# Adapter-plus-MoE FFN kernel: first weight chunk split across ScalarE and VectorE, and top-2 gating, exponentials and hw transposes done once per pair of tiles

A Trainium2 kernel in raw Bass, reviewed for correctness before it was run.

## The reference

~~~python
import numpy as np
import jax
import jax.numpy as jnp
def _softmax(x, axis=-1):
    return jax.nn.softmax(x, axis=axis)
def _gelu(x):
    return jax.nn.gelu(x, approximate=True)
def _silu(x):
    return jax.nn.silu(x)
def _sigmoid(x):
    return jax.nn.sigmoid(x)
def _layernorm(x, axis=-1, eps=1e-05):
    m = jnp.mean(x, axis=axis, keepdims=True)
    v = jnp.var(x, axis=axis, keepdims=True)
    return (x - m) / jnp.sqrt(v + eps)
def _scatter_add(tgt, idx, src, axis=0):
    return tgt.at[idx].add(src)
def _segment_sum(src, seg, n):
    return jax.ops.segment_sum(src, seg, n)
kernel_name = 'mk_adaln_ffn_d1_seqx_r8_30df48'
def setup_inputs(seed: int=0):
    np.random.seed(seed)
    _w = jnp.asarray
    def _rec_inputs():
        import jax
        import jax.numpy as jnp
        _rk = jax.random.key(seed)
        x = -7.109e-05 + 0.9999 * jax.random.normal(jax.random.fold_in(_rk, 1), (8, 128, 512), jnp.float32)
        _lenS = 128 - jax.random.randint(jax.random.fold_in(_rk, 7), (8,), 0, max(1, 128 // 4) + 1, jnp.int32)
        _lenS2 = 128 - jax.random.randint(jax.random.fold_in(_rk, 8), (8,), 0, max(1, 128 // 4) + 1, jnp.int32)
        itok_B_0_15 = jax.random.randint(jax.random.fold_in(_rk, 11), (8,), 0, 16, jnp.int32)
        return (x, itok_B_0_15)
    x, itok_B_0_15 = _rec_inputs()
    def _L0_cond_setup():
        import jax, jax.numpy as jnp
        import numpy as np
        SCALING = 16.0 / 16
        key = jax.random.key(seed)
        k1, k2, k3, k4, k5 = jax.random.split(key, 5)
        B, S, D_IN, D_OUT, R, N_ADPT = (8, 256, 512, 512, 16, 16)
        x = jax.random.normal(k1, (B, S, D_IN), dtype=jnp.float32)
        adapter_indices = jax.random.randint(k2, (B,), 0, N_ADPT, dtype=jnp.int32)
        W = jax.random.normal(k3, (D_IN, D_OUT), dtype=jnp.float32) * 0.02
        lora_A = jax.random.normal(k4, (N_ADPT, D_IN, R), dtype=jnp.float32) * 0.02
        lora_B = jax.random.normal(k5, (N_ADPT, R, D_OUT), dtype=jnp.float32) * 0.02
        return {'x': x, 'adapter_indices': adapter_indices, 'W': W, 'lora_A': lora_A, 'lora_B': lora_B}
    _L0_cond_all = _L0_cond_setup()
    _L0_cond_in = {k: v for k, v in _L0_cond_all.items() if k in ('W', 'lora_A', 'lora_B')}
    del _L0_cond_all
    def _L0_ffn_setup():
        import jax, jax.numpy as jnp
        import numpy as np
        BATCH, TOK, DIM, OUT = (4, 256, 512, 512)
        E, R, TOP_K = (8, 16, 2)
        SCALING = 16.0 / R
        key = jax.random.key(seed)
        ks = jax.random.split(key, 6)
        return {'x': jax.random.normal(ks[0], (BATCH, TOK, DIM), dtype=jnp.float32), 'W_base': jax.random.normal(ks[1], (OUT, DIM), dtype=jnp.float32) / np.sqrt(DIM), 'b_base': jax.random.normal(ks[2], (OUT,), dtype=jnp.float32) * 0.01, 'W_gate': jax.random.normal(ks[3], (E, DIM), dtype=jnp.float32) * 0.01, 'A': jax.random.normal(ks[4], (E, R, DIM), dtype=jnp.float32) / np.sqrt(DIM), 'B': jax.random.normal(ks[5], (OUT, OUT // OUT * R * 0 + R), dtype=jnp.float32)[None].repeat(E, 0) * 0.0 + jax.random.normal(ks[5], (E, OUT, R), dtype=jnp.float32) * 0.02}
    _L0_ffn_all = _L0_ffn_setup()
    _L0_ffn_in = {k: v for k, v in _L0_ffn_all.items() if k in ('W_base', 'b_base', 'W_gate', 'A', 'B')}
    del _L0_ffn_all
    return {'x': x, 'itok_B_0_15': itok_B_0_15, 'L0_cond_W': _L0_cond_in['W'], 'L0_cond_lora_A': _L0_cond_in['lora_A'], 'L0_cond_lora_B': _L0_cond_in['lora_B'], 'L0_ffn_W_base': _L0_ffn_in['W_base'], 'L0_ffn_b_base': _L0_ffn_in['b_base'], 'L0_ffn_W_gate': _L0_ffn_in['W_gate'], 'L0_ffn_A': _L0_ffn_in['A'], 'L0_ffn_B': _L0_ffn_in['B']}
def reference(x, itok_B_0_15, L0_cond_W, L0_cond_lora_A, L0_cond_lora_B, L0_ffn_W_base, L0_ffn_b_base, L0_ffn_W_gate, L0_ffn_A, L0_ffn_B):
    import jax
    import jax.numpy as jnp
    def _L0_cond_ref(x, adapter_indices, W, lora_A, lora_B):
        import jax, jax.numpy as jnp
        import numpy as np
        SCALING = 16.0 / 16
        base_out = jnp.einsum('bsi,io->bso', x, W)
        A = lora_A[adapter_indices]
        Bm = lora_B[adapter_indices]
        xr = jnp.einsum('bsi,bir->bsr', x, A)
        lora_out = jnp.einsum('bsr,bro->bso', xr, Bm)
        return base_out + lora_out * SCALING
    def _L0_ffn_ref(x, W_base, b_base, W_gate, A, B):
        import jax, jax.numpy as jnp
        import numpy as np
        BATCH, TOK, DIM, OUT = (4, 256, 512, 512)
        E, R, TOP_K = (8, 16, 2)
        SCALING = 16.0 / R
        result = jnp.einsum('bnd,od->bno', x, W_base) + b_base
        logits = jnp.einsum('bnd,ed->bne', x, W_gate)
        probs = jax.nn.softmax(logits.astype(jnp.float32), axis=-1)
        top_p, top_i = jax.lax.top_k(probs, TOP_K)
        top_p = top_p / jnp.sum(top_p, axis=-1, keepdims=True)
        top_p = top_p.astype(x.dtype)
        route_w = jnp.sum(jax.nn.one_hot(top_i, E, dtype=x.dtype) * top_p[..., None], axis=-2)
        h = jnp.einsum('bnd,erd->bner', x, A)
        hw = h * route_w[..., None]
        delta = jnp.einsum('bner,eor->bno', hw, B)
        return result + delta * SCALING
    x = x + _L0_ffn_ref(_L0_cond_ref(x, itok_B_0_15, L0_cond_W, L0_cond_lora_A, L0_cond_lora_B), L0_ffn_W_base, L0_ffn_b_base, L0_ffn_W_gate, L0_ffn_A, L0_ffn_B)
    return x
_drawn_inputs = setup_inputs
def setup_inputs(seed=0):
    import zlib
    import numpy as np
    out = dict(_drawn_inputs(seed))
    spreads = {}
    factors = {'L0_ffn_b_base': 6.242, 'L0_ffn_W_gate': 7.537}
    for name, (base, spread) in spreads.items():
        noise = np.random.default_rng([zlib.crc32(name.encode()), seed]).standard_normal(out[name].shape)
        drawn = base * np.exp(spread * noise) if base else spread * noise
        out[name] = jnp.asarray(drawn.astype(out[name].dtype))
    for name, factor in factors.items():
        out[name] = (out[name] * factor).astype(out[name].dtype)
    return out
~~~

## The kernel before

This version passed the check below.

~~~python
from contextlib import ExitStack
import concourse.bass as bass
from concourse import mybir
F32 = mybir.dt.float32
F32R = mybir.dt.float32r
U32 = mybir.dt.uint32
ALU = mybir.AluOpType
ACT = mybir.ActivationFunctionType
P = 128
NT = 8
D = 512
KC = D // P
R = 16
NA = 16
E = 8
ER = E * R
GH = E + ER
WIDE = GH + D
HALF = D // 2
LEFT = GH + HALF
OWN = R + LEFT
TOP = 2
PAIRS = NT // 2
Q = 64
ONES = 3 * R
ROWS = ONES + 2
COLS = Q + ROWS
FIRST = D - P
WARM_UPS = 24
X_EARLY = 4
DMA = 16
def adaln_ffn_kernel(nc, x_t, itok, fold_in, lora, ffn_b, bias, out):
    ctx = ExitStack()
    with ctx:
        def sb(name, shape, dt=F32):
            return ctx.enter_context(nc.sbuf_tensor(name, shape, dt))
        def sem(name):
            return ctx.enter_context(nc.semaphore(name))
        w_raw = sb("w_raw", [P, KC, D + WIDE])
        lora_raw = sb("lora_raw", [P, NT, 2 * KC * R])
        x_raw = sb("x_raw", [P, NT, KC, P])
        ffn_b_raw = sb("ffn_b_raw", [P, D])
        bias_raw = sb("bias_raw", [1, D])
        wt_hi = sb("wt_hi", [P, KC, D], F32R)
        wt_lo = sb("wt_lo", [P, KC, D], F32R)
        wg_hi = sb("wg_hi", [P, KC, WIDE], F32R)
        wg_lo = sb("wg_lo", [P, KC, WIDE], F32R)
        lb_hi = sb("lb_hi", [P, KC, 2, PAIRS, R], F32R)
        lb_lo = sb("lb_lo", [P, KC, 2, PAIRS, R], F32R)
        x_hi = sb("x_hi", [P, NT, KC, P], F32R)
        x_lo = sb("x_lo", [P, NT, KC, P], F32R)
        ffn_b_hi = sb("ffn_b_hi", [P, D], F32R)
        ffn_b_lo = sb("ffn_b_lo", [P, D], F32R)
        bias_hi = sb("bias_hi", [1, D], F32R)
        bias_lo = sb("bias_lo", [1, D], F32R)
        cl_hi = sb("cl_hi", [P, KC, OWN + R], F32R)
        cl_lo = sb("cl_lo", [P, KC, OWN + R], F32R)
        cr_hi = sb("cr_hi", [P, KC, HALF], F32R)
        cr_lo = sb("cr_lo", [P, KC, HALF], F32R)
        bw_hi = sb("bw_hi", [P, WIDE], F32R)
        bw_lo = sb("bw_lo", [P, WIDE], F32R)
        bw_rows = sb("bw_rows", [P, PAIRS, WIDE], F32R)
        xa_rows = sb("xa_rows", [P, 2, P])
        xa_t = sb("xa_t", [P, 2, P], F32R)
        top_val = sb("top_val", [P, 2, 8])
        top_idx = sb("top_idx", [P, 2, 8], U32)
        top_diff = sb("top_diff", [P, 2, TOP])
        top_exp = sb("top_exp", [P, 2, TOP])
        top_sum = sb("top_sum", [P, 2, 1])
        top_rcp = sb("top_rcp", [P, 2, 1])
        onehot = sb("onehot", [P, 2, TOP, E])
        weighted = sb("weighted", [P, 2, TOP, E])
        route = sb("route", [P, 2, E])
        hw = sb("hw", [P, 2, ER])
        hw_hi = sb("hw_hi", [P, 2, P], F32R)
        hw_lo = sb("hw_lo", [P, 2, P], F32R)
        y_out = sb("y_out", [P, NT, D])
        table_warm = sb("table_warm", [P, 1])
        ident = sb("ident", [P, P])
        expert_id = sb("expert_id", [P, E])
        bank = [ctx.enter_context(nc.psum_tensor(f"bank{i}", [P, 512], F32)) for i in range(8)]
        left_bank = bank[0:3] + bank[7:8]
        right_bank = bank[4:6]
        t1_bank, t2_bank = bank[3], bank[6]
        bwl_bank, bwr_bank = bank[6], bank[7]
        w_first_loaded = sem("w_first_loaded")
        wa_loaded = [sem(f"wa_loaded{m}") for m in range(KC)]
        wb_loaded = [sem(f"wb_loaded{m}") for m in range(KC)]
        x_loaded = [sem(f"x_loaded{t}") for t in range(NT)]
        lora_loaded, ffn_b_loaded, bias_loaded = sem("lora_loaded"), sem("ffn_b_loaded"), sem("bias_loaded")
        ident_zero, ident_ready, const_ready, pads_ready = (
            sem("ident_zero"), sem("ident_ready"), sem("const_ready"), sem("pads_ready"))
        w_hi_done, w_lo_done = sem("w_hi_done"), sem("w_lo_done")
        gh0_hi_done, gh0_lo_done = sem("gh0_hi_done"), sem("gh0_lo_done")
        lb_hi_done, lb_lo_done = sem("lb_hi_done"), sem("lb_lo_done")
        x_hi_done, x_lo_done = sem("x_hi_done"), sem("x_lo_done")
        ffn_b_hi_done, ffn_b_lo_done = sem("ffn_b_hi_done"), sem("ffn_b_lo_done")
        bias_hi_done, bias_lo_done = sem("bias_hi_done"), sem("bias_lo_done")
        cl_summed, cl_plus_i, cl_hi_done, cl_lo_done = sem("cl_summed"), sem("cl_plus_i"), sem("cl_hi_done"), sem("cl_lo_done")
        cr_summed, cr_plus_i, cr_hi_done, cr_lo_done = sem("cr_summed"), sem("cr_plus_i"), sem("cr_hi_done"), sem("cr_lo_done")
        bw_summed, bw_hi_done, bw_lo_done = sem("bw_summed"), sem("bw_hi_done"), sem("bw_lo_done")
        last_right_copied = sem("last_right_copied")
        bw_loaded = [sem(f"bw_loaded{q}") for q in range(PAIRS)]
        bias_rows_loaded = sem("bias_rows_loaded")
        la_hi_done, la_lo_done = sem("la_hi_done"), sem("la_lo_done")
        left_done, xa_hi_done, xa_done, t1_done, xa_t_done = (
            sem("left_done"), sem("xa_hi_done"), sem("xa_done"), sem("t1_done"), sem("xa_t_done"))
        lg_done, lz_done, gate_step, diff_done, exp_done, hw_done = (
            sem("lg_done"), sem("lz_done"), sem("gate_step"), sem("diff_done"), sem("exp_done"), sem("hw_done"))
        t2_done, hw_hi_done, hw_lo_done = sem("t2_done"), sem("hw_hi_done"), sem("hw_lo_done")
        zl_done, zr_done, yl_done, yr_done, out_stored = (
            sem("zl_done"), sem("zr_done"), sem("yl_done"), sem("yr_done"), sem("out_stored"))
        def raw_wt(m):
            return w_raw[:, m, 0:D]
        def raw_gh(m):
            return w_raw[:, m, D:D + GH]
        def wg_cols(m):
            return slice(GH, WIDE) if m == 0 else slice(0, WIDE)
        def raw_wg(m):
            return w_raw[:, m, D:][:, wg_cols(m)]
        def lb(t, h):
            return t[:, :, h]
        def raw_lb(h):
            return lora_raw[:, :, KC * R:].rearrange("p (q h) (c r) -> p h c q r", h=2, c=KC)[:, h]
        def raw_la(t):
            return lora_raw[:, t, 0:KC * R].rearrange("p (c r) -> p c r", c=KC)
        def own_rows(t):
            return slice(t % 2 * Q, t % 2 * Q + ROWS)
        def own_cols(t):
            return slice(0, OWN) if t % 2 == 0 else slice(R, R + OWN)
        def a_cols(t):
            return slice(0, R) if t % 2 == 0 else slice(OWN, OWN + R)
        def left(t):
            return left_bank[t % 4]
        def right(t):
            return right_bank[t % 2][:, 0:HALF]
        def fold_right(i):
            return bank[4 + i // 2][:, i % 2 * HALF:(i % 2 + 1) * HALF]
        GATE = slice(R, R + E)
        H = slice(R + E, R + GH)
        OUT_LEFT = slice(R + GH, OWN)
        LORA_LEFT = slice(R, OWN)
        block = ctx.enter_context(nc.Block())
        @block.sync
        def _(sp):
            sp.dma_start(w_raw[:, 0, FIRST:D + GH], fold_in[0, :, FIRST:D + GH]).then_inc(w_first_loaded, DMA)
            sp.dma_start(w_raw[:, 0, 0:FIRST], fold_in[0, :, 0:FIRST]).then_inc(wa_loaded[0], DMA)
            sp.dma_start(w_raw[:, 0, D + GH:], fold_in[0, :, D + GH:]).then_inc(wb_loaded[0], DMA)
            for m in range(1, KC):
                sp.dma_start(w_raw[:, m, 0:D + GH], fold_in[m, :, 0:D + GH]).then_inc(wa_loaded[m], DMA)
                sp.dma_start(w_raw[:, m, D + GH:], fold_in[m, :, D + GH:]).then_inc(wb_loaded[m], DMA)
            def load_x(t):
                sp.dma_start(x_raw[:, t], x_t[t]).then_inc(x_loaded[t], DMA)
            load_x(0)
            load_x(1)
            sp.dma_start(ffn_b_raw[:], ffn_b).then_inc(ffn_b_loaded, DMA)
            sp.dma_start(bias_raw[:], bias).then_inc(bias_loaded, DMA)
            sp.wait_ge(lora_loaded, NT * DMA)
            for t in range(2, NT):
                load_x(t)
            def spread(part, n, q, loaded):
                for h in range(2):
                    sp.dma_start(bw_rows[h * Q + n * R:h * Q + (n + 1) * R, q, :].bitcast(F32),
                                 part[h * Q + q * R:h * Q + (q + 1) * R, :].bitcast(F32)).then_inc(loaded, DMA)
            sp.wait_ge(pads_ready, 2)
            sp.wait_ge(bw_hi_done, 2)
            spread(bw_hi, 0, 0, bw_loaded[0])
            spread(bw_hi, 2, 0, bw_loaded[0])
            sp.wait_ge(bw_lo_done, 2)
            spread(bw_lo, 1, 0, bw_loaded[0])
            for q in range(1, PAIRS):
                spread(bw_hi, 0, q, bw_loaded[q])
                spread(bw_hi, 2, q, bw_loaded[q])
                spread(bw_lo, 1, q, bw_loaded[q])
            for t in range(NT - 1):
                sp.wait_ge(yl_done, t + 1)
                sp.wait_ge(yr_done, t + 1)
                sp.dma_start(out[t], y_out[:, t]).then_inc(out_stored, DMA)
            sp.wait_ge(last_right_copied, 1)
            sp.dma_start(out[NT - 1, :, HALF:], y_out[:, NT - 1, HALF:]).then_inc(out_stored, DMA)
            sp.wait_ge(out_stored, (NT + 1) * DMA)
        @block.gpsimd
        def _(pool):
            _, adapters = nc.values_load_multi_w_load_instructions(
                itok[0:1, :], engines=[mybir.EngineType.Pool], min_val=0, max_val=NA - 1)
            for b in range(NT):
                pool.dma_start(lora_raw[:, b, :], lora[bass.ds(adapters[b], 1), :, :].rearrange("a p c -> (a p) c")).then_inc(lora_loaded, DMA)
            nc.gpsimd.memset(ident[:], 0.0).then_inc(ident_zero, 1)
            pool.wait_ge(ident_zero, 1)
            nc.gpsimd.affine_select(out=ident[:], in_=ident[:], compare_op=ALU.not_equal, fill=1.0, base=0,
                                    pattern=[[-1, P]], channel_multiplier=1).then_inc(ident_ready, 1)
            nc.gpsimd.iota(expert_id[:], pattern=[[1, E]], base=0, channel_multiplier=0,
                           allow_small_or_imprecise_dtypes=True).then_inc(const_ready, 1)
            nc.gpsimd.memset(xa_rows[:], 0.0).then_inc(const_ready, 1)
            pool.wait_ge(const_ready, 2)
            for h in range(2):
                nc.gpsimd.memset(xa_rows[:, :, h * Q + ONES:h * Q + ROWS], 1.0).then_inc(const_ready, 1)
            pool.wait_ge(const_ready, 4)
            for h in range(2):
                nc.gpsimd.memset(bw_rows[h * Q + Q // 2:(h + 1) * Q, :, 0:GH].bitcast(F32), 0.0).then_inc(pads_ready, 1)
            pool.wait_ge(pads_ready, 2)
            pool.wait_ge(bias_loaded, DMA)
            nc.gpsimd.tensor_copy(bias_hi[:], bias_raw[:]).then_inc(bias_hi_done, 1)
            pool.wait_ge(bias_hi_done, 1)
            nc.gpsimd.tensor_tensor(bias_lo[:], bias_raw[:], bias_hi[:].bitcast(F32), ALU.subtract).then_inc(bias_lo_done, 1)
            pool.wait_ge(bias_lo_done, 1)
            for h in range(2):
                for n, part in enumerate((bias_hi, bias_lo)):
                    row = h * Q + ONES + n
                    pool.dma_start(bw_rows[row:row + 1, :, GH:].bitcast(F32),
                                   part[:].bitcast(F32).unsqueeze(1).broadcast_to([1, PAIRS, D])).then_inc(bias_rows_loaded, DMA)
            pool.wait_ge(lora_loaded, NT * DMA)
            for t in range(NT):
                if t >= 2:
                    pool.wait_ge(left_done, t - 1)
                nc.gpsimd.tensor_copy(cl_hi[:, :, a_cols(t)], raw_la(t)).then_inc(la_hi_done, 1)
                pool.wait_ge(la_hi_done, t + 1)
                nc.gpsimd.tensor_tensor(cl_lo[:, :, a_cols(t)], raw_la(t), cl_hi[:, :, a_cols(t)].bitcast(F32),
                                        ALU.subtract).then_inc(la_lo_done, 1)
                pool.wait_ge(la_lo_done, t + 1)
        @block.scalar
        def _(act):
            nc.scalar.activation(table_warm[:], nc.const_aps.tensor(0.0, [P, 1], F32), ACT.Exp)
            act.wait_ge(w_first_loaded, DMA)
            for m in range(KC):
                act.wait_ge(wa_loaded[m], DMA)
                nc.scalar.copy(wt_hi[:, m, :], raw_wt(m)).then_inc(w_hi_done, 1)
                act.wait_ge(wb_loaded[m], DMA)
                nc.scalar.copy(wg_hi[:, m, wg_cols(m)], raw_wg(m)).then_inc(w_hi_done, 1)
            nc.scalar.copy(wg_hi[:, 0, 0:GH], raw_gh(0)).then_inc(gh0_hi_done, 1)
            def split_x(t):
                act.wait_ge(x_loaded[t], DMA)
                nc.scalar.copy(x_hi[:, t], x_raw[:, t]).then_inc(x_hi_done, 1)
            split_x(0)
            split_x(1)
            act.wait_ge(lora_loaded, NT * DMA)
            for h in range(2):
                nc.scalar.copy(lb(lb_hi, h), raw_lb(h)).then_inc(lb_hi_done, 1)
            act.wait_ge(ffn_b_loaded, DMA)
            nc.scalar.copy(ffn_b_hi[:], ffn_b_raw[:]).then_inc(ffn_b_hi_done, 1)
            for i in range(KC):
                act.wait_ge(cl_summed, i + 1)
                if i < 2:
                    act.wait_ge(cl_plus_i, i + 1)
                nc.scalar.copy(cl_hi[:, i, LORA_LEFT], bank[i][:, 0:LEFT]).then_inc(cl_hi_done, 1)
            for n in range(2):
                act.wait_ge(cr_summed, n + 1)
                if n == 1:
                    act.wait_ge(cr_plus_i, 1)
                nc.scalar.copy(cr_hi[:, 2 * n:2 * n + 2, :].rearrange("p c n -> p (c n)"), bank[4 + n][:]).then_inc(cr_hi_done, 1)
            split_x(2)
            act.wait_ge(bw_summed, 1)
            nc.scalar.copy(bw_hi[:, 0:LEFT], bwl_bank[:, 0:LEFT]).then_inc(bw_hi_done, 1)
            nc.scalar.copy(bw_hi[:, LEFT:], bwr_bank[:, 0:HALF]).then_inc(bw_hi_done, 1)
            split_x(3)
            def copy_xa_t(q):
                act.wait_ge(t1_done, q + 1)
                if q >= 2:
                    act.wait_ge(lz_done, q - 1)
                nc.scalar.copy(xa_t[0:COLS, q % 2, :], t1_bank[0:COLS, 0:P]).then_inc(xa_t_done, 1)
            def exp_top(t):
                act.wait_ge(diff_done, t + 1)
                nc.scalar.activation(top_exp[:, t % 2], top_diff[:, t % 2], ACT.Exp,
                                     accum_out=top_sum[:, t % 2]).then_inc(exp_done, 1)
            def split_hw(t):
                act.wait_ge(t2_done, t + 1)
                if t >= 2:
                    act.wait_ge(zr_done, t - 1)
                nc.scalar.copy(hw_hi[:, t % 2, :], t2_bank[:, 0:P]).then_inc(hw_hi_done, 1)
            def copy_left(t):
                act.wait_ge(zl_done, t + 1)
                nc.scalar.copy(y_out[:, t, 0:HALF], left(t)[:, OUT_LEFT]).then_inc(yl_done, 1)
            def copy_right(t):
                act.wait_ge(zr_done, t + 1)
                nc.scalar.copy(y_out[:, t, HALF:], right(t)).then_inc(yr_done, 1)
            for q in range(PAIRS):
                t = 2 * q
                copy_xa_t(q)
                if q >= 1:
                    copy_left(t - 2)
                exp_top(t)
                if q >= 1:
                    copy_right(t - 2)
                    copy_left(t - 1)
                    copy_right(t - 1)
                exp_top(t + 1)
                if t + X_EARLY < NT:
                    split_x(t + X_EARLY)
                split_hw(t)
                if t + X_EARLY < NT:
                    split_x(t + X_EARLY + 1)
                split_hw(t + 1)
            copy_left(NT - 2)
            copy_right(NT - 2)
            copy_left(NT - 1)
            act.wait_ge(yl_done, NT)
            act.dma_start(out[NT - 1, :, 0:HALF], y_out[:, NT - 1, 0:HALF]).then_inc(out_stored, DMA)
        @block.vector
        def _(dve):
            def lo(out, raw, hi, done):
                nc.vector.tensor_tensor(out, raw, hi.bitcast(F32), ALU.subtract).then_inc(done, 1)
            for m in range(KC):
                dve.wait_ge(w_hi_done, 2 * m + 1)
                lo(wt_lo[:, m, :], raw_wt(m), wt_hi[:, m, :], w_lo_done)
                dve.wait_ge(w_hi_done, 2 * m + 2)
                lo(wg_lo[:, m, wg_cols(m)], raw_wg(m), wg_hi[:, m, wg_cols(m)], w_lo_done)
            dve.wait_ge(gh0_hi_done, 1)
            lo(wg_lo[:, 0, 0:GH], raw_gh(0), wg_hi[:, 0, 0:GH], gh0_lo_done)
            def split_x(t):
                dve.wait_ge(x_hi_done, t + 1)
                lo(x_lo[:, t], x_raw[:, t], x_hi[:, t], x_lo_done)
            split_x(0)
            split_x(1)
            for h in range(2):
                dve.wait_ge(lb_hi_done, h + 1)
                lo(lb(lb_lo, h), raw_lb(h), lb(lb_hi, h), lb_lo_done)
            dve.wait_ge(ffn_b_hi_done, 1)
            lo(ffn_b_lo[:], ffn_b_raw[:], ffn_b_hi[:], ffn_b_lo_done)
            def split_left(i):
                dve.wait_ge(cl_hi_done, i + 1)
                lo(cl_lo[:, i, LORA_LEFT], bank[i][:, 0:LEFT], cl_hi[:, i, LORA_LEFT], cl_lo_done)
            def split_right(n):
                dve.wait_ge(cr_hi_done, n + 1)
                lo(cr_lo[:, 2 * n:2 * n + 2, :].rearrange("p c n -> p (c n)"), bank[4 + n][:],
                   cr_hi[:, 2 * n:2 * n + 2, :].rearrange("p c n -> p (c n)"), cr_lo_done)
            dve.wait_ge(ident_ready, 1)
            for i in range(2):
                dve.wait_ge(cl_summed, i + 1)
                diag = bank[i][:, GH + i * P:GH + (i + 1) * P]
                nc.vector.tensor_tensor(diag, diag, ident[:], ALU.add).then_inc(cl_plus_i, 1)
            for i in range(KC):
                split_left(i)
            dve.wait_ge(cr_summed, 2)
            for n in range(2):
                diag = bank[5][:, n * (HALF + P):n * (HALF + P) + P]
                add = nc.vector.tensor_tensor(diag, diag, ident[:], ALU.add)
            add.then_inc(cr_plus_i, 1)
            for n in range(2):
                split_right(n)
            split_x(2)
            dve.wait_ge(bw_hi_done, 1)
            lo(bw_lo[:, 0:LEFT], bwl_bank[:, 0:LEFT], bw_hi[:, 0:LEFT], bw_lo_done)
            dve.wait_ge(bw_hi_done, 2)
            lo(bw_lo[:, LEFT:], bwr_bank[:, 0:HALF], bw_hi[:, LEFT:], bw_lo_done)
            split_x(3)
            steps = [0]
            def step(instruction):
                instruction.then_inc(gate_step, 1)
                steps[0] += 1
                dve.wait_ge(gate_step, steps[0])
            def split_xa(t):
                q = t // 2
                dve.wait_ge(left_done, t + 1)
                if q >= 2:
                    dve.wait_ge(t1_done, q - 1)
                xa = left(t)[:, a_cols(t)].unsqueeze(1).broadcast_to([P, 2, R])
                at = t % 2 * Q
                rows = xa_rows[:, q % 2, at:at + ONES].rearrange("p (n r) -> p n r", n=3)
                nc.vector.tensor_copy(rows[:, 0:2, :].bitcast(F32R), xa).then_inc(xa_hi_done, 1)
                dve.wait_ge(xa_hi_done, t + 1)
                nc.vector.tensor_tensor(rows[:, 2, :].bitcast(F32R), xa[:, 0, :], rows[:, 0, :], ALU.subtract).then_inc(xa_done, 1)
            def split_hw(t):
                dve.wait_ge(hw_hi_done, t + 1)
                if t >= 2:
                    dve.wait_ge(zr_done, t - 1)
                lo(hw_lo[:, t % 2, :], t2_bank[:, 0:P], hw_hi[:, t % 2, :], hw_lo_done)
            def gate(t):
                n = t % 2
                logits = left(t)[:, GATE]
                h = left(t)[:, H].rearrange("p (e r) -> p e r", e=E)
                dve.wait_ge(lg_done, t // 2 + 1)
                step(nc.vector.max(top_val[:, n], logits))
                nc.vector.tensor_scalar(top_diff[:, n], top_val[:, n, 0:TOP], top_val[:, n, 0:1], None,
                                        ALU.subtract).then_inc(diff_done, 1)
                step(nc.vector.max_index(top_idx[:, n], top_val[:, n], logits))
                step(nc.vector.tensor_tensor(onehot[:, n], expert_id[:].unsqueeze(1).broadcast_to([P, TOP, E]),
                                             top_idx[:, n, 0:TOP].unsqueeze(2).broadcast_to([P, TOP, E]), ALU.is_equal))
                dve.wait_ge(exp_done, t + 1)
                nc.vector.reciprocal(top_rcp[:, n], top_sum[:, n])
                step(nc.vector.tensor_tensor(weighted[:, n], onehot[:, n],
                                             top_exp[:, n].unsqueeze(2).broadcast_to([P, TOP, E]), ALU.mult))
                step(nc.vector.tensor_tensor(route[:, n], weighted[:, n, 0, :], weighted[:, n, 1, :], ALU.add))
                if t >= 2:
                    dve.wait_ge(t2_done, t - 1)
                nc.vector.scalar_tensor_tensor(out=hw[:, n].rearrange("p (e r) -> p e r", e=E), in0=h,
                                               scalar=top_rcp[:, n], in1=route[:, n].unsqueeze(2).broadcast_to([P, E, R]),
                                               op0=ALU.mult, op1=ALU.mult).then_inc(hw_done, 1)
            dve.wait_ge(const_ready, 4)
            split_xa(0)
            split_xa(1)
            for t in range(0, NT, 2):
                gate(t)
                gate(t + 1)
                if t + 2 < NT:
                    split_xa(t + 2)
                split_hw(t)
                if t + X_EARLY < NT:
                    split_x(t + X_EARLY)
                if t + 2 < NT:
                    split_xa(t + 3)
                split_hw(t + 1)
                if t + X_EARLY < NT:
                    split_x(t + X_EARLY + 1)
            dve.wait_ge(zr_done, NT)
            nc.vector.tensor_copy(y_out[:, NT - 1, HALF:], right(NT - 1)).then_inc(last_right_copied, 1)
        @block.tensor
        def _(pe):
            def product(out, a_hi, a_lo, b_hi, b_lo, first, last):
                nc.tensor.matmul(out, a_hi, b_hi, start=first, stop=False, skip_group_check=True)
                nc.tensor.matmul(out, a_hi, b_lo, start=False, stop=False, skip_group_check=True)
                return nc.tensor.matmul(out, a_lo, b_hi, start=False, stop=last, skip_group_check=True)
            def fold_pass(m, w, wg):
                cols = slice(GH, LEFT) if m == 0 else slice(0, LEFT)
                for i in range(KC):
                    rows = slice(i * P, (i + 1) * P)
                    nc.tensor.matmul(bank[i][:, cols], w[:, m, rows], wg[:, m, cols],
                                     start=False, stop=False, skip_group_check=True)
                    nc.tensor.matmul(fold_right(i), w[:, m, rows], wg[:, m, LEFT:],
                                     start=(m == 0 and w is wt_hi and wg is wg_hi and i % 2 == 0), stop=False, skip_group_check=True)
            def Left(t, chunks):
                pe.wait_ge(x_lo_done, t + 1)
                pe.wait_ge(la_lo_done, t + 1)
                if t >= 4:
                    pe.wait_ge(yl_done, t - 3)
                for c in chunks:
                    if t == 0:
                        pe.wait_ge(cl_lo_done, c + 1)
                    mm = product(left(t)[:, own_cols(t)], x_hi[:, t, c, :], x_lo[:, t, c, :],
                                 cl_hi[:, c, own_cols(t)], cl_lo[:, c, own_cols(t)], c == 0, False)
                if chunks[-1] == KC - 1:
                    mm.then_inc(left_done, 1)
            def Right(t, chunks):
                if t >= 2 and chunks[0] == 0:
                    pe.wait_ge(yr_done, t - 1)
                for c in chunks:
                    if t == 0:
                        pe.wait_ge(cr_lo_done, c // 2 + 1)
                    product(right(t), x_hi[:, t, c, :], x_lo[:, t, c, :], cr_hi[:, c, :], cr_lo[:, c, :], c == 0, False)
            def T1(q):
                pe.wait_ge(xa_done, 2 * q + 2)
                if q == 0:
                    pe.wait_ge(ident_ready, 1)
                    pe.wait_ge(const_ready, 4)
                if q >= 1:
                    pe.wait_ge(xa_t_done, q)
                nc.tensor.transpose(t1_bank[0:COLS, 0:P], xa_rows[:, q % 2, 0:COLS], ident[:]).then_inc(t1_done, 1)
            def Lora_left(q):
                pe.wait_ge(xa_t_done, q + 1)
                if q == 0:
                    pe.wait_ge(pads_ready, 2)
                    pe.wait_ge(bias_rows_loaded, 4 * DMA)
                pe.wait_ge(bw_loaded[q], 6 * DMA)
                for t in (2 * q, 2 * q + 1):
                    rows = own_rows(t)
                    mm = nc.tensor.matmul(left(t)[:, LORA_LEFT], xa_t[rows, q % 2, :], bw_rows[rows, q, 0:LEFT],
                                          start=False, stop=False, skip_group_check=True)
                mm.then_inc(lg_done, 1)
            def Lora_right(q):
                for t in (2 * q, 2 * q + 1):
                    rows = own_rows(t)
                    mm = nc.tensor.matmul(right(t), xa_t[rows, q % 2, :], bw_rows[rows, q, LEFT:],
                                          start=False, stop=False, skip_group_check=True)
                mm.then_inc(lz_done, 1)
            def T2(t):
                pe.wait_ge(hw_done, t + 1)
                if t == 0:
                    pe.wait_ge(bw_lo_done, 2)
                if t >= 1:
                    pe.wait_ge(hw_lo_done, t)
                nc.tensor.transpose(t2_bank[:, 0:P], hw[:, t % 2, :], ident[:]).then_inc(t2_done, 1)
            def Delta(t):
                if t == 0:
                    pe.wait_ge(ffn_b_lo_done, 1)
                pe.wait_ge(hw_lo_done, t + 1)
                product(left(t)[:, OUT_LEFT], hw_hi[:, t % 2, :], hw_lo[:, t % 2, :], ffn_b_hi[:, 0:HALF], ffn_b_lo[:, 0:HALF],
                        False, True).then_inc(zl_done, 1)
                product(right(t), hw_hi[:, t % 2, :], hw_lo[:, t % 2, :], ffn_b_hi[:, HALF:], ffn_b_lo[:, HALF:],
                        False, True).then_inc(zr_done, 1)
            def Last_delta():
                t = NT - 1
                halves = ((left(t)[:, OUT_LEFT], slice(0, HALF), zl_done), (right(t), slice(HALF, D), zr_done))
                pe.wait_ge(hw_hi_done, t + 1)
                for z, cols, _ in halves:
                    nc.tensor.matmul(z, hw_hi[:, t % 2, :], ffn_b_hi[:, cols], start=False, stop=False, skip_group_check=True)
                    nc.tensor.matmul(z, hw_hi[:, t % 2, :], ffn_b_lo[:, cols], start=False, stop=False, skip_group_check=True)
                pe.wait_ge(hw_lo_done, t + 1)
                for z, cols, done in halves:
                    nc.tensor.matmul(z, hw_lo[:, t % 2, :], ffn_b_hi[:, cols], start=False, stop=True, skip_group_check=True).then_inc(done, 1)
            ones = nc.const_aps.tensor(1.0, [P, P], mybir.dt.bfloat16)
            for _ in range(WARM_UPS):
                nc.tensor.matmul(bwr_bank[:, 0:P], ones, ones, start=True, stop=True)
            pe.wait_ge(w_first_loaded, DMA)
            for i in (3, 0, 1, 2):
                if i == 0:
                    pe.wait_ge(wa_loaded[0], DMA)
                nc.tensor.matmul(bank[i][:, 0:GH], w_raw[:, 0, i * P:(i + 1) * P], raw_gh(0),
                                 start=True, stop=False, skip_group_check=True)
            for m in range(KC - 1):
                pe.wait_ge(w_hi_done, 2 * m + 2)
                fold_pass(m, wt_hi, wg_hi)
                pe.wait_ge(w_lo_done, 2 * m + 1)
                fold_pass(m, wt_lo, wg_hi)
                pe.wait_ge(w_lo_done, 2 * m + 2)
                fold_pass(m, wt_hi, wg_lo)
            m = KC - 1
            pe.wait_ge(w_lo_done, 2 * KC)
            for i in range(KC):
                rows = slice(i * P, (i + 1) * P)
                product(bank[i][:, 0:LEFT], wt_hi[:, m, rows], wt_lo[:, m, rows], wg_hi[:, m, 0:LEFT], wg_lo[:, m, 0:LEFT],
                        False, True).then_inc(cl_summed, 1)
            for i in range(KC):
                rows = slice(i * P, (i + 1) * P)
                mm = product(fold_right(i), wt_hi[:, m, rows], wt_lo[:, m, rows], wg_hi[:, m, LEFT:], wg_lo[:, m, LEFT:],
                             False, True)
                if i % 2 == 1:
                    mm.then_inc(cr_summed, 1)
            pe.wait_ge(lb_lo_done, 2)
            pe.wait_ge(gh0_lo_done, 1)
            for m in range(KC):
                b_hi, b_lo = lb_hi[:, m].rearrange("p h q r -> p (h q r)"), lb_lo[:, m].rearrange("p h q r -> p (h q r)")
                product(bwl_bank[:, 0:LEFT], b_hi, b_lo, wg_hi[:, m, 0:LEFT], wg_lo[:, m, 0:LEFT], m == 0, m == KC - 1)
                mm = product(bwr_bank[:, 0:HALF], b_hi, b_lo, wg_hi[:, m, LEFT:], wg_lo[:, m, LEFT:], m == 0, m == KC - 1)
            mm.then_inc(bw_summed, 1)
            ALL = (0, 1, 2, 3)
            Left(0, ALL)
            Left(1, ALL)
            Right(0, ALL)
            T1(0)
            Right(1, ALL)
            Lora_left(0)
            Lora_right(0)
            Left(2, ALL)
            T2(0)
            Left(3, ALL)
            T2(1)
            Delta(0)
            T1(1)
            Delta(1)
            Lora_left(1)
            Left(4, ALL)
            T2(2)
            Left(5, ALL)
            T2(3)
            for q in range(2, PAIRS):
                t = 2 * q
                Right(t - 2, ALL)
                T1(q)
                Right(t - 1, ALL)
                Lora_left(q)
                Lora_right(q - 1)
                Delta(t - 2)
                Delta(t - 1)
                if t + 2 < NT:
                    Left(t + 2, ALL)
                    T2(t)
                    Left(t + 3, ALL)
                    T2(t + 1)
            t = NT - 2
            Right(t, ALL)
            T2(t)
            Right(t + 1, (0, 1))
            T2(t + 1)
            Right(t + 1, (2, 3))
            Lora_right(PAIRS - 1)
            Delta(t)
            Last_delta()
def kernel(x, itok_B_0_15, L0_cond_W, L0_cond_lora_A, L0_cond_lora_B, L0_ffn_W_base, L0_ffn_b_base,
           L0_ffn_W_gate, L0_ffn_A, L0_ffn_B):
    import numpy as np
    import concourse.bacc as bacc
    from concourse.bass_utils import run_bass_kernel_spmd
    a = np.asarray
    def chunked(w):
        return a(w).reshape(KC, P, -1)
    fold_in = np.concatenate([chunked(a(L0_cond_W).T), chunked(a(L0_ffn_W_gate).T),
                              chunked(a(L0_ffn_A).reshape(ER, D).T), chunked(a(L0_ffn_W_base).T)], axis=2)
    lora_a = a(L0_cond_lora_A).reshape(NA, KC, P, R).transpose(0, 2, 1, 3).reshape(NA, P, KC * R)
    lora_b = a(L0_cond_lora_B).transpose(0, 2, 1).reshape(NA, KC, P, R).transpose(0, 2, 1, 3).reshape(NA, P, KC * R)
    arrays = {
        "x_t": a(x).reshape(NT, P, KC, P).transpose(0, 3, 2, 1),
        "itok": a(itok_B_0_15).reshape(1, NT),
        "fold_in": fold_in,
        "lora": np.concatenate([lora_a, lora_b], axis=2),
        "ffn_b": a(L0_ffn_B).transpose(0, 2, 1).reshape(ER, D),
        "bias": a(L0_ffn_b_base).reshape(1, D),
    }
    arrays = {name: np.ascontiguousarray(v) for name, v in arrays.items()}
    nc = bacc.Bacc("TRN2", target_bir_lowering=False, num_devices=1)
    args = [nc.dram_tensor(name, v.shape, mybir.dt.from_np(v.dtype), kind="ExternalInput").ap()
            for name, v in arrays.items()]
    out = nc.dram_tensor("out", (NT, P, D), F32, kind="ExternalOutput").ap()
    adaln_ffn_kernel(nc, *args, out)
    result = run_bass_kernel_spmd(nc, [arrays], core_ids=[0])
    return result.results[0]["out"]
~~~

## The change

The change shortens the fold's start and cuts the number of small instructions in the gating chain. VectorE rounds columns `GH:LEFT` of the first weight chunk while ScalarE rounds the rest, so TensorE can begin the left half of the fold sooner. Gating, Exp, the hw transposes and the hi/lo split of hw then run once per pair of tiles. Both transposes of a pair share one PSUM bank, and the gate semaphores count pairs instead of tiles.

~~~diff
--- before.py
+++ after.py
@@ -82,9 +82,9 @@
         left_bank = bank[0:3] + bank[7:8]
         right_bank = bank[4:6]
         t1_bank, t2_bank = bank[3], bank[6]
         bwl_bank, bwr_bank = bank[6], bank[7]
-        w_first_loaded = sem("w_first_loaded")
+        w_first_loaded, wb_left_hi_done = sem("w_first_loaded"), sem("wb_left_hi_done")
         wa_loaded = [sem(f"wa_loaded{m}") for m in range(KC)]
         wb_loaded = [sem(f"wb_loaded{m}") for m in range(KC)]
         x_loaded = [sem(f"x_loaded{t}") for t in range(NT)]
         lora_loaded, ffn_b_loaded, bias_loaded = sem("lora_loaded"), sem("ffn_b_loaded"), sem("bias_loaded")
@@ -225,9 +225,12 @@
             for m in range(KC):
                 act.wait_ge(wa_loaded[m], DMA)
                 nc.scalar.copy(wt_hi[:, m, :], raw_wt(m)).then_inc(w_hi_done, 1)
                 act.wait_ge(wb_loaded[m], DMA)
-                nc.scalar.copy(wg_hi[:, m, wg_cols(m)], raw_wg(m)).then_inc(w_hi_done, 1)
+                if m == 0:
+                    nc.scalar.copy(wg_hi[:, 0, LEFT:], w_raw[:, 0, D + LEFT:]).then_inc(w_hi_done, 1)
+                else:
+                    nc.scalar.copy(wg_hi[:, m, :], raw_wg(m)).then_inc(w_hi_done, 1)
             nc.scalar.copy(wg_hi[:, 0, 0:GH], raw_gh(0)).then_inc(gh0_hi_done, 1)
             def split_x(t):
                 act.wait_ge(x_loaded[t], DMA)
                 nc.scalar.copy(x_hi[:, t], x_raw[:, t]).then_inc(x_hi_done, 1)
@@ -257,17 +260,16 @@
                 act.wait_ge(t1_done, q + 1)
                 if q >= 2:
                     act.wait_ge(lz_done, q - 1)
                 nc.scalar.copy(xa_t[0:COLS, q % 2, :], t1_bank[0:COLS, 0:P]).then_inc(xa_t_done, 1)
-            def exp_top(t):
-                act.wait_ge(diff_done, t + 1)
-                nc.scalar.activation(top_exp[:, t % 2], top_diff[:, t % 2], ACT.Exp,
-                                     accum_out=top_sum[:, t % 2]).then_inc(exp_done, 1)
-            def split_hw(t):
-                act.wait_ge(t2_done, t + 1)
-                if t >= 2:
-                    act.wait_ge(zr_done, t - 1)
-                nc.scalar.copy(hw_hi[:, t % 2, :], t2_bank[:, 0:P]).then_inc(hw_hi_done, 1)
+            def exp_top(q):
+                act.wait_ge(diff_done, q + 1)
+                nc.scalar.activation(top_exp[:], top_diff[:], ACT.Exp).then_inc(exp_done, 1)
+            def split_hw(q):
+                act.wait_ge(t2_done, q + 1)
+                if q >= 1:
+                    act.wait_ge(zr_done, 2 * q)
+                nc.scalar.copy(hw_hi[:], t2_bank[:, 0:2 * P].rearrange("p (n s) -> p n s", n=2)).then_inc(hw_hi_done, 1)
             def copy_left(t):
                 act.wait_ge(zl_done, t + 1)
                 nc.scalar.copy(y_out[:, t, 0:HALF], left(t)[:, OUT_LEFT]).then_inc(yl_done, 1)
             def copy_right(t):
@@ -277,20 +279,18 @@
                 t = 2 * q
                 copy_xa_t(q)
                 if q >= 1:
                     copy_left(t - 2)
-                exp_top(t)
+                exp_top(q)
                 if q >= 1:
                     copy_right(t - 2)
                     copy_left(t - 1)
                     copy_right(t - 1)
-                exp_top(t + 1)
                 if t + X_EARLY < NT:
                     split_x(t + X_EARLY)
-                split_hw(t)
+                split_hw(q)
                 if t + X_EARLY < NT:
                     split_x(t + X_EARLY + 1)
-                split_hw(t + 1)
             copy_left(NT - 2)
             copy_right(NT - 2)
             copy_left(NT - 1)
             act.wait_ge(yl_done, NT)
@@ -298,8 +298,11 @@
         @block.vector
         def _(dve):
             def lo(out, raw, hi, done):
                 nc.vector.tensor_tensor(out, raw, hi.bitcast(F32), ALU.subtract).then_inc(done, 1)
+            dve.wait_ge(wb_loaded[0], DMA)
+            nc.vector.tensor_copy(wg_hi[:, 0, GH:LEFT], w_raw[:, 0, D + GH:D + LEFT]).then_inc(wb_left_hi_done, 1)
+            dve.wait_ge(wb_left_hi_done, 1)
             for m in range(KC):
                 dve.wait_ge(w_hi_done, 2 * m + 1)
                 lo(wt_lo[:, m, :], raw_wt(m), wt_hi[:, m, :], w_lo_done)
                 dve.wait_ge(w_hi_done, 2 * m + 2)
@@ -358,49 +361,55 @@
                 rows = xa_rows[:, q % 2, at:at + ONES].rearrange("p (n r) -> p n r", n=3)
                 nc.vector.tensor_copy(rows[:, 0:2, :].bitcast(F32R), xa).then_inc(xa_hi_done, 1)
                 dve.wait_ge(xa_hi_done, t + 1)
                 nc.vector.tensor_tensor(rows[:, 2, :].bitcast(F32R), xa[:, 0, :], rows[:, 0, :], ALU.subtract).then_inc(xa_done, 1)
-            def split_hw(t):
-                dve.wait_ge(hw_hi_done, t + 1)
-                if t >= 2:
-                    dve.wait_ge(zr_done, t - 1)
-                lo(hw_lo[:, t % 2, :], t2_bank[:, 0:P], hw_hi[:, t % 2, :], hw_lo_done)
-            def gate(t):
-                n = t % 2
-                logits = left(t)[:, GATE]
-                h = left(t)[:, H].rearrange("p (e r) -> p e r", e=E)
-                dve.wait_ge(lg_done, t // 2 + 1)
-                step(nc.vector.max(top_val[:, n], logits))
-                nc.vector.tensor_scalar(top_diff[:, n], top_val[:, n, 0:TOP], top_val[:, n, 0:1], None,
+            def split_hw(q):
+                dve.wait_ge(hw_hi_done, q + 1)
+                if q >= 1:
+                    dve.wait_ge(zr_done, 2 * q)
+                lo(hw_lo[:], t2_bank[:, 0:2 * P].rearrange("p (n s) -> p n s", n=2), hw_hi[:], hw_lo_done)
+            def logits(t):
+                return left(t)[:, GATE]
+            def gates(q):
+                pair = (2 * q, 2 * q + 1)
+                dve.wait_ge(lg_done, q + 1)
+                for n, t in enumerate(pair):
+                    top = nc.vector.max(top_val[:, n], logits(t))
+                step(top)
+                nc.vector.tensor_tensor(top_diff[:], top_val[:, :, 0:TOP], top_val[:, :, 0:1].broadcast_to([P, 2, TOP]),
                                         ALU.subtract).then_inc(diff_done, 1)
-                step(nc.vector.max_index(top_idx[:, n], top_val[:, n], logits))
-                step(nc.vector.tensor_tensor(onehot[:, n], expert_id[:].unsqueeze(1).broadcast_to([P, TOP, E]),
-                                             top_idx[:, n, 0:TOP].unsqueeze(2).broadcast_to([P, TOP, E]), ALU.is_equal))
-                dve.wait_ge(exp_done, t + 1)
-                nc.vector.reciprocal(top_rcp[:, n], top_sum[:, n])
-                step(nc.vector.tensor_tensor(weighted[:, n], onehot[:, n],
-                                             top_exp[:, n].unsqueeze(2).broadcast_to([P, TOP, E]), ALU.mult))
-                step(nc.vector.tensor_tensor(route[:, n], weighted[:, n, 0, :], weighted[:, n, 1, :], ALU.add))
-                if t >= 2:
-                    dve.wait_ge(t2_done, t - 1)
-                nc.vector.scalar_tensor_tensor(out=hw[:, n].rearrange("p (e r) -> p e r", e=E), in0=h,
-                                               scalar=top_rcp[:, n], in1=route[:, n].unsqueeze(2).broadcast_to([P, E, R]),
-                                               op0=ALU.mult, op1=ALU.mult).then_inc(hw_done, 1)
+                for n, t in enumerate(pair):
+                    top = nc.vector.max_index(top_idx[:, n], top_val[:, n], logits(t))
+                step(top)
+                step(nc.vector.tensor_tensor(onehot[:], expert_id[:].unsqueeze(1).unsqueeze(1).broadcast_to([P, 2, TOP, E]),
+                                             top_idx[:, :, 0:TOP].unsqueeze(3).broadcast_to([P, 2, TOP, E]), ALU.is_equal))
+                dve.wait_ge(exp_done, q + 1)
+                step(nc.vector.tensor_tensor(top_sum[:], top_exp[:, :, 0:1], top_exp[:, :, 1:2], ALU.add))
+                nc.vector.reciprocal(top_rcp[:], top_sum[:])
+                step(nc.vector.tensor_tensor(weighted[:], onehot[:], top_exp[:].unsqueeze(3).broadcast_to([P, 2, TOP, E]),
+                                             ALU.mult))
+                step(nc.vector.tensor_tensor(route[:], weighted[:, :, 0, :], weighted[:, :, 1, :], ALU.add))
+                if q >= 1:
+                    dve.wait_ge(t2_done, q)
+                for n, t in enumerate(pair):
+                    weigh = nc.vector.scalar_tensor_tensor(
+                        out=hw[:, n].rearrange("p (e r) -> p e r", e=E), in0=left(t)[:, H].rearrange("p (e r) -> p e r", e=E),
+                        scalar=top_rcp[:, n], in1=route[:, n].unsqueeze(2).broadcast_to([P, E, R]),
+                        op0=ALU.mult, op1=ALU.mult)
+                weigh.then_inc(hw_done, 1)
             dve.wait_ge(const_ready, 4)
             split_xa(0)
             split_xa(1)
-            for t in range(0, NT, 2):
-                gate(t)
-                gate(t + 1)
+            for q in range(PAIRS):
+                t = 2 * q
+                gates(q)
                 if t + 2 < NT:
                     split_xa(t + 2)
-                split_hw(t)
+                split_hw(q)
+                if t + 2 < NT:
+                    split_xa(t + 3)
                 if t + X_EARLY < NT:
                     split_x(t + X_EARLY)
-                if t + 2 < NT:
-                    split_xa(t + 3)
-                split_hw(t + 1)
-                if t + X_EARLY < NT:
                     split_x(t + X_EARLY + 1)
             dve.wait_ge(zr_done, NT)
             nc.vector.tensor_copy(y_out[:, NT - 1, HALF:], right(NT - 1)).then_inc(last_right_copied, 1)
         @block.tensor
@@ -415,9 +424,9 @@
                     rows = slice(i * P, (i + 1) * P)
                     nc.tensor.matmul(bank[i][:, cols], w[:, m, rows], wg[:, m, cols],
                                      start=False, stop=False, skip_group_check=True)
                     nc.tensor.matmul(fold_right(i), w[:, m, rows], wg[:, m, LEFT:],
-                                     start=(m == 0 and w is wt_hi and wg is wg_hi and i % 2 == 0), stop=False, skip_group_check=True)
+                                     start=False, stop=False, skip_group_check=True)
             def Left(t, chunks):
                 pe.wait_ge(x_lo_done, t + 1)
                 pe.wait_ge(la_lo_done, t + 1)
                 if t >= 4:
@@ -460,31 +469,33 @@
                     rows = own_rows(t)
                     mm = nc.tensor.matmul(right(t), xa_t[rows, q % 2, :], bw_rows[rows, q, LEFT:],
                                           start=False, stop=False, skip_group_check=True)
                 mm.then_inc(lz_done, 1)
-            def T2(t):
-                pe.wait_ge(hw_done, t + 1)
-                if t == 0:
+            def T2(q):
+                pe.wait_ge(hw_done, q + 1)
+                if q == 0:
                     pe.wait_ge(bw_lo_done, 2)
-                if t >= 1:
-                    pe.wait_ge(hw_lo_done, t)
-                nc.tensor.transpose(t2_bank[:, 0:P], hw[:, t % 2, :], ident[:]).then_inc(t2_done, 1)
+                if q >= 1:
+                    pe.wait_ge(hw_lo_done, q)
+                for n in range(2):
+                    mm = nc.tensor.transpose(t2_bank[:, n * P:(n + 1) * P], hw[:, n, :], ident[:])
+                mm.then_inc(t2_done, 1)
             def Delta(t):
                 if t == 0:
                     pe.wait_ge(ffn_b_lo_done, 1)
-                pe.wait_ge(hw_lo_done, t + 1)
+                pe.wait_ge(hw_lo_done, t // 2 + 1)
                 product(left(t)[:, OUT_LEFT], hw_hi[:, t % 2, :], hw_lo[:, t % 2, :], ffn_b_hi[:, 0:HALF], ffn_b_lo[:, 0:HALF],
                         False, True).then_inc(zl_done, 1)
                 product(right(t), hw_hi[:, t % 2, :], hw_lo[:, t % 2, :], ffn_b_hi[:, HALF:], ffn_b_lo[:, HALF:],
                         False, True).then_inc(zr_done, 1)
             def Last_delta():
                 t = NT - 1
                 halves = ((left(t)[:, OUT_LEFT], slice(0, HALF), zl_done), (right(t), slice(HALF, D), zr_done))
-                pe.wait_ge(hw_hi_done, t + 1)
+                pe.wait_ge(hw_hi_done, PAIRS)
                 for z, cols, _ in halves:
                     nc.tensor.matmul(z, hw_hi[:, t % 2, :], ffn_b_hi[:, cols], start=False, stop=False, skip_group_check=True)
                     nc.tensor.matmul(z, hw_hi[:, t % 2, :], ffn_b_lo[:, cols], start=False, stop=False, skip_group_check=True)
-                pe.wait_ge(hw_lo_done, t + 1)
+                pe.wait_ge(hw_lo_done, PAIRS)
                 for z, cols, done in halves:
                     nc.tensor.matmul(z, hw_lo[:, t % 2, :], ffn_b_hi[:, cols], start=False, stop=True, skip_group_check=True).then_inc(done, 1)
             ones = nc.const_aps.tensor(1.0, [P, P], mybir.dt.bfloat16)
             for _ in range(WARM_UPS):
@@ -495,10 +506,21 @@
                     pe.wait_ge(wa_loaded[0], DMA)
                 nc.tensor.matmul(bank[i][:, 0:GH], w_raw[:, 0, i * P:(i + 1) * P], raw_gh(0),
                                  start=True, stop=False, skip_group_check=True)
             for m in range(KC - 1):
-                pe.wait_ge(w_hi_done, 2 * m + 2)
-                fold_pass(m, wt_hi, wg_hi)
+                if m == 0:
+                    pe.wait_ge(w_hi_done, 1)
+                    pe.wait_ge(wb_left_hi_done, 1)
+                    for i in range(KC):
+                        nc.tensor.matmul(bank[i][:, GH:LEFT], wt_hi[:, 0, i * P:(i + 1) * P], wg_hi[:, 0, GH:LEFT],
+                                         start=False, stop=False, skip_group_check=True)
+                    pe.wait_ge(w_hi_done, 2)
+                    for i in range(KC):
+                        nc.tensor.matmul(fold_right(i), wt_hi[:, 0, i * P:(i + 1) * P], wg_hi[:, 0, LEFT:],
+                                         start=(i % 2 == 0), stop=False, skip_group_check=True)
+                else:
+                    pe.wait_ge(w_hi_done, 2 * m + 2)
+                    fold_pass(m, wt_hi, wg_hi)
                 pe.wait_ge(w_lo_done, 2 * m + 1)
                 fold_pass(m, wt_lo, wg_hi)
                 pe.wait_ge(w_lo_done, 2 * m + 2)
                 fold_pass(m, wt_hi, wg_lo)
@@ -529,19 +551,19 @@
             Right(1, ALL)
             Lora_left(0)
             Lora_right(0)
             Left(2, ALL)
+            Left(3, (0, 1))
             T2(0)
-            Left(3, ALL)
-            T2(1)
+            Left(3, (2, 3))
             Delta(0)
             T1(1)
             Delta(1)
             Lora_left(1)
             Left(4, ALL)
-            T2(2)
-            Left(5, ALL)
-            T2(3)
+            Left(5, (0, 1))
+            T2(1)
+            Left(5, (2, 3))
             for q in range(2, PAIRS):
                 t = 2 * q
                 Right(t - 2, ALL)
                 T1(q)
@@ -551,17 +573,14 @@
                 Delta(t - 2)
                 Delta(t - 1)
                 if t + 2 < NT:
                     Left(t + 2, ALL)
-                    T2(t)
+                    T2(q)
                     Left(t + 3, ALL)
-                    T2(t + 1)
             t = NT - 2
             Right(t, ALL)
-            T2(t)
-            Right(t + 1, (0, 1))
-            T2(t + 1)
-            Right(t + 1, (2, 3))
+            T2(PAIRS - 1)
+            Right(t + 1, ALL)
             Lora_right(PAIRS - 1)
             Delta(t)
             Last_delta()
 def kernel(x, itok_B_0_15, L0_cond_W, L0_cond_lora_A, L0_cond_lora_B, L0_ffn_W_base, L0_ffn_b_base,
~~~

## The check

The check is the build for the chip, then a run in the instruction-level simulator with its race detector on. The run must end, and the outputs must be finite and agree with the reference within bounds. The ways it can end:

A. it passes
B. a data race: two accesses to the same memory (SBUF, PSUM or DRAM) that nothing orders, a PSUM bank conflict among them
C. a semaphore race: a wait that different increments can meet, or an increment or clear that is not ordered with a wait and can change what the wait sees
D. deadlock or hang: instructions wait on each other for ever, whether the build finds the cycle, the simulator stops, or the run times out
E. NaN or inf turns up in an output or on the way
F. wrong values: finite, but they differ from the reference by more than the check allows
G. a read of memory that was never written or still holds another tile's data, or an access out of bounds
H. the build refuses the kernel: no space, an operand or instruction that the hardware rules do not allow, or a check of the builder such as low-precision accumulation
I. the chip stops the program with an error

## The review, before the run

**First weight chunk.**
- ScalarE writes `wg_hi[:, 0, LEFT:]` (256 columns) and VectorE writes `wg_hi[:, 0, GH:LEFT]` (256 columns). They do not overlap, and `0:GH` still comes later under `gh0_hi_done`.
- VectorE waits `wb_loaded[0]` before its copy and waits its own `wb_left_hi_done` before going on. Its `lo` over `GH:WIDE` also waits `w_hi_done` 2.
- TensorE waits `w_hi_done` 1 and `wb_left_hi_done` 1 for the left matmuls, then `w_hi_done` 2 for the right ones. Later readers of these columns follow in TensorE order.

**Written-bits in the fold.** The raw `0:GH` matmuls open banks 0–3 with `start=True`, so `GH:LEFT` with `start=False` overwrites as before. `start=(i % 2 == 0)` opens banks 4 and 5 once each, and odd `i` lands on cleared bits. `fold_pass` now always passes `start=False`, and its remaining calls already evaluated to False.

**Counts.** `diff_done`, `exp_done`, `hw_done`, `t2_done`, `hw_hi_done` and `hw_lo_done` each rise once per pair, to 4. Every wait is converted: `T2` uses `q + 1` and `q`, `Delta` uses `t // 2 + 1`, `Last_delta` uses `PAIRS`. `zl_done`, `zr_done`, `yl_done`, `yr_done` and `left_done` still count tiles. The split calls `Left(3, (0, 1))` and `(2, 3)` increment `left_done` once, because only chunk 3 triggers it.

**Buffers reused.**
- `hw_hi` and `hw_lo` are now rewritten whole, so both deltas of the previous pair must be finished. `wait_ge(zr_done, 2 * q)` says exactly that. VectorE's earlier read of `hw_hi` precedes ScalarE's rewrite through `hw_lo_done`, `T2(q)` and `t2_done`.
- `hw` is protected by `wait_ge(t2_done, q)`, signalled on the second transpose.
- `top_diff` is rewritten only after `exp_done` of the previous pair. `top_exp` is rewritten after `diff_done`, which VectorE issues after its stepped reads.
- `top_val`, `top_rcp` and `route` are separated from their next writes by later `gate_step` waits.

**One increment for two VectorE instructions** (max, max_index, weigh). The increment sits on the last of an in-order pair. The passing version already did this with `cr_plus_i`, where ScalarE reads both diagonals.

**Bank 6.** The two transposes fill `0:P` and `P:2P`. The Trainium skill's "PSUM — Partial Sum Buffer" page says a starting matmul clears bits and keeps data, and that packed transposes in one bank are fine. ScalarE reads after `t2_done`, VectorE after `hw_hi_done`, and the next `T2` after `hw_lo_done`. `T2(0)` also waits `bw_lo_done` 2 for the old contents.

**Other banks.** While `gates(1)` reads banks 2 and 7, TensorE fills banks 0 and 1. During `gates(2)` on banks 0 and 1, TensorE works on 2, 4, 5 and 7. A `Delta` cannot re-enter a bank being gated, because it needs `hw_lo_done` of that pair.

**Deadlock.** This deserves the least trust, since ScalarE now waits for a whole pair.
- Pair 1: `exp_top(1)` needs `Lora_left(1)`, which needs `copy_xa_t(1)`, already issued on ScalarE. `Left(5)` needs `yl_done` 2, which follows `exp_top(1)`; its `lg_done` 2 precedes `Left(4)` on TensorE.
- `split_hw(1)` needs `T2(1)` and `zr_done` 2, and `Delta(1)` precedes both. `T1(2)` needs `split_xa(5)`, which follows VectorE's `split_hw(1)`; TensorE has passed `T2(1)` and `Left(5)` by then.
- Pair 2: `Left(7)` needs `yl_done` 4, which follows `exp_top(2)` and `Delta(3)`, both satisfied earlier.
- Pair 3: `Right(7)` needs `yr_done` 6, after `exp_top(3)` and `Delta(5)`. `split_hw(3)` needs `zr_done` 6. No cycle appears.

**Shapes and numerics.** The new `tensor_tensor` operands have at most three free dimensions, as many as the existing `lb` split has. The Exp sum is now an explicit add of two terms, the same arithmetic. `lo` is taken from the actual `hi`, so rounding by VectorE costs nothing.

Chances: A 91%, B 3%, C 1%, D 1%, E 0.5%, F 1.5%, G 0.5%, H 1%, I 0.5%.

Forecast: A

## The result

The version passed the check. It also gave the right result on a Trainium2 chip.

## Which parts matter

Each of these was run through the same check:

- the change without its part at lines 302 to 402 (from `for m in range(KC):`) of the kernel before: read memory that it had not written, or went out of bounds ("RuntimeError: Attempt to read data for sbuf tensor wg_hi (id: 13) accessed memory that's partially uninitialized")
- the change without its part at lines 419 to 474 (from `start=(m == 0 and w is wt_hi and wg is wg_hi and i % 2 == 0), stop=Fal`) of the kernel before: deadlocked ("DeadlockException: Deadlock detected! / simulate(): machine quiescent with 30 timeline(s) still parked — deadlock: /   core 0 I-101: parked on SemWait { wait: SyncWait { sync_type: semaphore, id: 173, ant_name: Some("yr_done"), wait_mode: sem_ge_imm, wait_value: Some(1), wait_reg: None }, receive_overhead_ns: 0 }")

## Why

The riskiest part is the change of unit. `hw_done`, `t2_done`, `hw_hi_done` and `hw_lo_done` now rise once per pair, while `zl_done`, `zr_done`, `yl_done`, `yr_done` and `left_done` still count tiles. `Delta` crosses the two units with `pe.wait_ge(hw_lo_done, t // 2 + 1)`, so Delta(0) and Delta(1) both ask for 1, which `split_hw(0)` on VectorE supplies.

The second left-out run shows what this line holds. Lines 419 to 474 put back the old `T2` body, and `pe.wait_ge(hw_lo_done, t + 1)` in `Delta`. Delta(1) then waits for `hw_lo_done` 2. That increment comes from `split_hw(1)`, which needs `t2_done` 2 (through `hw_hi_done`) and `zr_done` 2. T2(1) stands after Delta(1) in TensorE's code, and Delta(1) itself supplies `zr_done` 2. TensorE therefore waits on its own later work.

The printed wait fits this by counting. TensorE never reaches `Lora_left(1)`, so `lg_done` stays below 2 and VectorE's `gates(1)` gives no second `diff_done`. ScalarE stays in `exp_top(1)`, which its code places before `copy_right(0)`. The sync engine's first output trip asks for `yr_done` 1, the wait that is shown. `copy_left(0)` comes before `exp_top(1)`, so `yl_done` 1 had been met. The message shows one of 30 parked timelines; the rest of the chain is read from the code.

The second risk is the split ownership of `wg_hi[:, 0, ...]`. ScalarE's copy counted by `w_hi_done` 2 now covers only `wg_hi[:, 0, LEFT:]` (its later copy, under `gh0_hi_done`, writes `0:GH`), so VectorE's copy to `wg_hi[:, 0, GH:LEFT]` is the sole source of 256 columns. TensorE waits `wb_left_hi_done` 1 before reading them, and VectorE waits the same count before its `lo`.

Without lines 302 to 402 the run reads partially uninitialized `wg_hi`. Nothing would then raise `wb_left_hi_done`, so TensorE could not have passed its wait. The reader must be VectorE's `lo` over `GH:WIDE`, released by `w_hi_done` 2.

`hw_hi` and `hw_lo` are rewritten whole, so both earlier deltas must have read them. `zr_done` at `2 * q` says that outright. `T2(q)` also stands after `Delta(2 * q - 1)` in TensorE's code, so `t2_done` at `q + 1` already follows those reads as long as TensorE completes in order; a smaller `zr_done` count was not run.

In the fold, `start=(i % 2 == 0)` opens banks 4 and 5 once each. A `start=True` for odd `i` would clear the bits of the even half, so its next matmul would overwrite the partial sum (not run). This follows from the zero region described in the Trainium skill's "PSUM — Partial Sum Buffer". The old flag expression in `fold_pass` is False for every remaining call, so restoring it in the second run changed nothing there.

Bank 6 now takes two transposes before one `t2_done`. `T2(q)` waits `hw_lo_done` q, so both halves have been read before they are rewritten. `T2(0)` waits `bw_lo_done` 2 for the earlier tenant.

The runs do not separate the paired `top_diff`, `onehot` and `route` instructions, the explicit `top_sum` add, or the single increments on the last of two VectorE instructions. For those the evidence is the clean pass and the code.

## On a chip

A simulator pass leaves open timing effects between VectorE instructions: the Trainium skill's "VectorE: DVE Perf Modes" reports stale same-engine reads when no semaphore stands between consecutive instructions, and here the `step` after the two `max` and the `step` after the two `max_index` instructions wait on the second of the pair alone. The right result on a Trainium2 chip makes trouble there unlikely, but one reported result does not cover every timing.

## The review in hindsight

The forecast was right. The deciding step was the counts paragraph, which checked that every consumer had moved to pairs and quoted "`Delta` uses `t // 2 + 1`". The second left-out run restores the old form of exactly that wait, together with the old `T2`, and deadlocks. The review also placed its least trust in deadlock, which is where that run fails.

The first-chunk paragraph checked the two column ranges and both waits on `wb_left_hi_done`. The first left-out run confirms that VectorE's copy is indispensable.

One real looseness: the deadlock walk says `split_hw(1)` "needs `T2(1)` and `zr_done` 2, and `Delta(1)` precedes both". Delta(1) is what supplies `zr_done` 2, and the walk never says that Delta(1) itself is let through by `hw_lo_done` 1. That is the link on which the whole order hangs, and it is only implied by the counts above it.

## What to carry to other kernels

When a semaphore changes from one increment per tile to one per pair, rewrite every wait on it and look hardest at code that still runs per tile. A leftover `t + 1` can make an engine wait for an increment that depends on its own later instruction, as the run with the old `T2` and `Delta` wait showed. When one engine's write is narrowed so that another can take a share, check that the ranges together cover everything later read, and that each reader waits on the writer of every part it reads.
